# A change to a kernel

A Trainium2 kernel in raw Bass. Each change is traced through the code before it is run; then its result is given, and at the end why.

## The inputs

From the reference program:

~~~python
kernel_name = 'mk_dlrm_tower_d1_rec_r8_60fe41'
~~~

The reference program's inputs, by name, type and shape:

~~~text
dense_ctx: float32 [512, 16]
ids: int32 [512, 32]
tbl_0: float32 [12500, 64]
tbl_1: float32 [12500, 64]
tbl_2: float32 [12500, 64]
tbl_3: float32 [125000, 64]
tbl_4: float32 [1000, 64]
tbl_5: float32 [12500, 64]
tbl_6: float32 [1250, 64]
tbl_7: float32 [1000, 64]
tbl_8: float32 [1250, 64]
tbl_9: float32 [1250, 64]
tbl_10: float32 [12500, 64]
tbl_11: float32 [1000, 64]
tbl_12: float32 [1250, 64]
tbl_13: float32 [125000, 64]
tbl_14: float32 [125000, 64]
tbl_15: float32 [1000, 64]
tbl_16: float32 [1000, 64]
tbl_17: float32 [12500, 64]
tbl_18: float32 [12500, 64]
tbl_19: float32 [1000, 64]
tbl_20: float32 [12500, 64]
tbl_21: float32 [1000, 64]
tbl_22: float32 [1250, 64]
tbl_23: float32 [1000, 64]
tbl_24: float32 [1250, 64]
tbl_25: float32 [1250, 64]
tbl_26: float32 [1250, 64]
tbl_27: float32 [1000, 64]
tbl_28: float32 [1000, 64]
tbl_29: float32 [1250, 64]
tbl_30: float32 [1000, 64]
tbl_31: float32 [1000, 64]
W_top1: float32 [272, 512]
b_top1: float32 [512]
W_top2: float32 [512, 256]
b_top2: float32 [256]
W_top3: float32 [256, 1]
L0_rec_kernel: float32 [64, 496, 64]
L0_rec_W: float32 [256, 496]
L0_rec_b: float32 [256]
~~~

## The kernel

This version passes the check below.

~~~python
from contextlib import ExitStack
import concourse.bass as bass
from concourse import mybir
FIELDS, DIM = 32, 64
PAIRS = FIELDS * (FIELDS - 1) // 2
PAIR_SPLIT = 4
PBLOCK = PAIRS // PAIR_SPLIT
BATCH, ROWS = 512, 128
TILES = BATCH // ROWS
STEPS = TILES // 2
D1, CTX, H1, H2 = 256, 16, 512, 256
GROUP = 4
GROUPS = FIELDS // GROUP
MIXED_FROM = 5
SPLIT_FIELDS = [j for j in range(FIELDS) if j // GROUP >= MIXED_FROM and j % GROUP >= GROUP // 2]
WHOLE_FIELDS = [j for j in range(1, FIELDS) if j not in SPLIT_FIELDS]
MIXED_GROUPS = GROUPS - MIXED_FROM
ACT_SHARE = 0.47
POOL_UNITS = (21, 24, 27, 30, 33, 36, 39, 42)
EARLY_GATHERS = 16
POOL_LEVELS = (32, 16, 8)
POOL_LAG = 5
KCHUNK = 16 * DIM
RAW_BUFFERS = 3
def first_column(j):
    return sum(k for k in WHOLE_FIELDS if k < j and k % 2 == j % 2) * DIM
def first_split_column(j):
    return sum(k for k in SPLIT_FIELDS if k < j) * DIM
KCOLS = max(first_column(j) + j * DIM for j in WHOLE_FIELDS)
KCHUNKS = -(-KCOLS // KCHUNK)
SPLIT_COLS = first_split_column(FIELDS)
def cut_units():
    order = []
    for group in range(GROUPS):
        kinds = [], []
        for j in range(max(1, group * GROUP), (group + 1) * GROUP):
            parts = 1 if j <= 16 else 2 if j < FIELDS - 2 else 3
            edges = [j * c // parts for c in range(parts + 1)]
            kinds[j in SPLIT_FIELDS].extend((j, a, b - a) for a, b in zip(edges, edges[1:]))
        for c in range(max(map(len, kinds))):
            order += [kind[c] for kind in kinds if c < len(kind)]
    return order
UNITS_OF = cut_units()
UNITS = len(UNITS_OF)
SEED = 2 * UNITS
T_BUFFERS = 3
PRODUCT_BUFFERS = 8
assert UNITS % T_BUFFERS == 0 and UNITS % PRODUCT_BUFFERS == 0
TAIL_STAGES = 5
TAIL_PARTS = {14: (0, 0, 4), 19: (1, 0, 1), 20: (1, 1, 2), 24: (2, 0, 1), 25: (2, 1, 2), 27: (2, 2, 3),
              28: (2, 3, 4), 34: (3, 0, 1), 35: (3, 1, 2), 40: (4, 0, 1)}
TAIL_BLOCKS = (PAIR_SPLIT, D1 // 128, H1 // 128, H2 // 128, 1)
LAST_PIJ_AT = 46
LAST_PIJ_BLOCKS = PAIR_SPLIT - 1
def act_pairs(u):
    if u in POOL_UNITS:
        return 0
    pairs = [0 if v in POOL_UNITS else UNITS_OF[v][2] for v in range(u + 1)]
    share = round(sum(pairs) * ACT_SHARE) - round(sum(pairs[:u]) * ACT_SHARE)
    return min(max(1, share), max(1, UNITS_OF[u][2] - 1))
def sums_behind(u):
    own = [u - 1] if u > 1 and u - 1 not in POOL_UNITS else []
    pooled = [u - POOL_LAG] if u - POOL_LAG in POOL_UNITS else []
    return own + pooled + ([u] if u == UNITS - 1 else [])
DVE_ORDER = [v for u in range(UNITS) for v in sums_behind(u)]
ACT_ORDER = [u for u in range(UNITS) if u not in POOL_UNITS]
assert sorted(DVE_ORDER) == list(range(1, UNITS)) and POOL_LAG < PRODUCT_BUFFERS
def summed(order, u):
    if u < 0:
        return summed(order, u + UNITS) - len(order)
    while u >= 0 and u not in order:
        u -= 1
    return order.index(u) + 1 if u >= 0 else 0
ROWS_AT = {2: 3, 6: 4, 14: 5, 21: 6, 29: 7, 37: 0, 41: 1, 45: 2}
FIRST_ROWS_AT = {0: 1, 3: 2, 7: 3, 9: 4, 14: 5, 21: 6, 29: 7, 37: 0, 41: 1, 45: 2}
NEXT_TILE_FROM = 37
ROWS_LAG = 2
ROW_SLOTS = 4
def in_last_pij(v):
    j, i0, _ = UNITS_OF[v]
    return j * (j - 1) // 2 + i0 < LAST_PIJ_BLOCKS * PBLOCK
def begins_group(u):
    group = UNITS_OF[u][0] // GROUP
    return group if u == 0 or UNITS_OF[u - 1][0] // GROUP != group else None
def in_slot(group):
    return [g for g in range(MIXED_FROM, GROUPS) if g % 2 == group % 2]
def rows_at(eng, step, h, u, do, lag=0):
    group, first = ROWS_AT.get(u - lag), FIRST_ROWS_AT.get(u - lag)
    if h == 0 and group != first:
        if first is not None:
            with eng.If(step < 1):
                do(step, h, first)
        if group is not None:
            with eng.If(step > 0):
                do(step, h, group)
    elif group is not None and u - lag < NEXT_TILE_FROM:
        do(step, h, group)
    elif group is not None and h == 0:
        do(step, 1, group)
    elif group is not None:
        with eng.If(step < STEPS - 1):
            do(step + 1, 0, group)
def units_through(group):
    if group < 0:
        return units_through(group + GROUPS) - UNITS
    return sum(j // GROUP <= group for j, *_ in UNITS_OF)
SPLIT_AHEAD = 3
SPLIT_LAG = 1
SPLIT_AT = {3 * c: j for c, j in enumerate(SPLIT_FIELDS[SPLIT_AHEAD:])}
def build(nc, tables, ids, k_cols, k_twice, w_pairs, b_pairs, ctx_t, w1, b1, w2, b2, w3, y):
    f32, f32r, i32 = mybir.dt.float32, mybir.dt.float32r, mybir.dt.int32
    ALU, ACT, AX = mybir.AluOpType, mybir.ActivationFunctionType, mybir.AxisListType
    ctx = ExitStack()
    with ctx:
        def sb(name, shape, dt=f32):
            return ctx.enter_context(nc.sbuf_tensor(name, shape, dt))
        def sem(name):
            return ctx.enter_context(nc.semaphore(name))
        k_sb = sb("k_sb", [128, KCOLS])
        ids_sb = sb("ids_sb", [ROWS, TILES + 1, FIELDS], i32)
        rows_id = [sb(f"rows_id{h}", [ROWS, FIELDS], i32) for h in range(2)]
        emb = [sb(f"emb{h}", [ROWS, FIELDS * DIM]) for h in range(2)]
        emb_t = [[sb(f"emb_t{s}{p}", [128, GROUP // 2 * ROWS]) for p in range(2)] for s in range(ROW_SLOTS)]
        emb_parts = [[sb(f"emb_parts{s}{p}", [128, 2, ROWS], f32r) for p in range(2)] for s in range(2)]
        k_raw = [sb(f"k_raw{r}", [128, (FIELDS - 1) * DIM]) for r in range(RAW_BUFFERS)]
        k_split = sb("k_split", [128, SPLIT_COLS], f32r)
        product = [sb(f"product{g}", [ROWS, 16, DIM]) for g in range(PRODUCT_BUFFERS)]
        pij = [sb(f"pij{h}", [ROWS, PAIRS]) for h in range(2)]
        pij_t = sb("pij_t", [PBLOCK, PAIR_SPLIT, ROWS])
        z_t = sb("z_t", [128, D1 // 128, ROWS])
        h1_t = sb("h1_t", [128, H1 // 128, ROWS])
        h2_t = sb("h2_t", [128, H2 // 128, ROWS])
        y_row = sb("y_row", [1, ROWS + BATCH])
        ident = sb("ident", [128, 128])
        w_pairs_sb = sb("w_pairs_sb", [PBLOCK, PAIR_SPLIT, D1])
        b_pairs_sb = sb("b_pairs_sb", [128, D1 // 128])
        ctx_sb = sb("ctx_sb", [CTX, ROWS + BATCH])
        w1z_sb = sb("w1z_sb", [128, D1 // 128, H1])
        w1c_sb = sb("w1c_sb", [CTX, H1])
        b1_sb = sb("b1_sb", [128, H1 // 128])
        w2_sb = sb("w2_sb", [128, H1 // 128, H2])
        b2_sb = sb("b2_sb", [128, H2 // 128])
        w3_sb = sb("w3_sb", [128, H2 // 128])
        t_ps = [ctx.enter_context(nc.psum_tensor(f"t_ps{p}", [ROWS, 16, DIM], f32))
                for p in range(T_BUFFERS)]
        emb_ps = ctx.enter_context(nc.psum_tensor("emb_ps", [128, 512], f32))
        tail_ps = ctx.enter_context(nc.psum_tensor("tail_ps", [128, 512], f32))
        ids_loaded = sem("ids_loaded")
        ids_copied = sem("ids_copied")
        gathered = [[sem(f"gathered{h}_{g}") for g in range(GROUPS)] for h in range(2)]
        k_loaded = [sem(f"k_loaded{c}") for c in range(KCHUNKS)]
        raw_loaded = [sem(f"raw_loaded{r}") for r in range(RAW_BUFFERS)]
        k_hi_ready = sem("k_hi_ready")
        k_split_ready = sem("k_split_ready")
        pool_added = sem("pool_added")
        weights_loaded = sem("weights_loaded")
        zeroed = sem("zeroed")
        ident_ready = sem("ident_ready")
        emb_in_psum = sem("emb_in_psum")
        emb_copied = sem("emb_copied")
        emb_split = sem("emb_split")
        rows_doubled = [sem(f"rows_doubled{s}") for s in range(2)]
        t_ready = sem("t_ready")
        product_ready = sem("product_ready")
        act_summed = sem("act_summed")
        dve_summed = sem("dve_summed")
        tail_mm = sem("tail_mm")
        tail_out = sem("tail_out")
        last_mm = sem("last_mm")
        last_act = sem("last_act")
        last_dve = sem("last_dve")
        y_stored = sem("y_stored")
        gathers_begun = sem("gathers_begun")
        WEIGHTS = [(w_pairs_sb[:, :, :], w_pairs), (b_pairs_sb[:, :], b_pairs),
                   (w1z_sb[:, :, :], w1[0:D1, :].rearrange("(c p) o -> p c o", p=128)),
                   (ctx_sb[:, :], ctx_t), (w1c_sb[:, :], w1[D1:D1 + CTX, :]), (b1_sb[:, :], b1),
                   (w2_sb[:, :, :], w2.rearrange("(c p) o -> p c o", p=128)),
                   (b2_sb[:, :], b2), (w3_sb[:, :], w3)]
        banks = [emb_ps[:, 0:ROWS]]
        banks += [t_ps[c // 2][:, c % 2 * 8:c % 2 * 8 + ROWS // DIM, :].rearrange("p a e -> p (a e)") for c in range(6)]
        banks += [tail_ps[:, 0:ROWS]]
        z_ps, h1_ps, h2_ps = banks[0:2], banks[2:6], banks[6:8]
        assert len(z_ps) == D1 // 128 and len(h1_ps) == H1 // 128 and len(h2_ps) == H2 // 128
        block = ctx.enter_context(nc.Block())
        @block.sync
        def _(sp):
            sp.dma_start(ids_sb[:, 0:TILES, :], ids.rearrange("(t b) f -> b t f", b=ROWS)).then_inc(ids_loaded, 16)
            for c in range(KCHUNKS):
                if c >= 1:
                    sp.wait_ge(gathered[0][min(c - 1, GROUPS - 2)], 16 * GROUP)
                cols = slice(c * KCHUNK, min((c + 1) * KCHUNK, KCOLS))
                sp.dma_start(k_sb[:, cols], k_cols[:, cols]).then_inc(k_loaded[c], 16)
            with sp.Fori(0, STEPS) as step:
                for h in range(2):
                    for c in range(MIXED_GROUPS):
                        slot = (MIXED_FROM + c) % 2
                        sp.wait_ge(emb_split, SEED + (step * 2 + h) * MIXED_GROUPS + c + 1)
                        for p in range(2):
                            own, other = slice(p * DIM, (p + 1) * DIM), slice((1 - p) * DIM, (2 - p) * DIM)
                            parts = emb_parts[slot][p]
                            sp.dma_start(parts[other, :, :].bitcast(f32), parts[own, :, :].bitcast(f32))\
                              .then_inc(rows_doubled[slot], 16)
                        if h == 0 and c == 0:
                            with sp.If(step < 1):
                                for to, of in WEIGHTS:
                                    sp.dma_start(to, of).then_inc(weights_loaded, 16)
            sp.wait_ge(last_act, 7)
            sp.dma_start(y, y_row[:, ROWS:ROWS + BATCH]).then_inc(y_stored, 16)
            sp.wait_ge(y_stored, 16)
        @block.gpsimd
        def _(pool):
            pool.memset(ident[:, :], 0.0).then_inc(ident_ready, 1)
            pool.wait_ge(ident_ready, 1)
            pool.affine_select(out=ident[:, :], in_=ident[:, :], compare_op=ALU.not_equal, fill=1.0,
                               base=0, pattern=[[-1, 128]], channel_multiplier=1).then_inc(ident_ready, 1)
            pool.wait_ge(ids_loaded, 16)
            def begin_gathers(step, h):
                pool.wait_ge(product_ready, SEED + (step * 2 + h - 1) * UNITS)
                pool.tensor_copy(rows_id[h][:, :], ids_sb[:, bass.ds(step * 2 + h, 1), :]
                                 if not isinstance(step, int) else ids_sb[:, step * 2 + h, :])\
                    .then_inc(ids_copied, 1)
                pool.wait_ge(ids_copied, step * 2 + h + 1)
                pool.sem_inc(gathers_begun, 1)
            def gather(h, fields):
                for f in fields:
                    pool.indirect_dma_start(
                        emb[h][:, f * DIM:(f + 1) * DIM], None, tables[f],
                        bass.IndirectOffsetOnAxis(rows_id[h][:, f:f + 1], 0),
                    ).then_inc(gathered[h][f // GROUP], 16)
            def add_products(step, h, u):
                tile, n = step * 2 + h, UNITS_OF[u][2]
                pool.wait_ge(product_ready, SEED + tile * UNITS + u + 1)
                for c, left in enumerate(POOL_LEVELS):
                    begun = (tile * len(POOL_UNITS) + POOL_UNITS.index(u)) * len(POOL_LEVELS) + c
                    terms = product[u % PRODUCT_BUFFERS]
                    if c > 0:
                        pool.wait_ge(pool_added, begun)
                    pool.tensor_tensor(terms[:, 0:n, 0:left], terms[:, 0:n, 0:left],
                                       terms[:, 0:n, left:2 * left], ALU.add).then_inc(pool_added, 1)
            def gather_next(step, h, fields):
                if h == 0:
                    gather(1, fields)
                else:
                    with pool.If(step < STEPS - 1):
                        gather(0, fields)
            begin_gathers(0, 0)
            gather(0, range(FIELDS))
            with pool.Fori(0, STEPS) as step:
                for h in range(2):
                    if h == 0:
                        begin_gathers(step, 1)
                    else:
                        with pool.If(step < STEPS - 1):
                            begin_gathers(step + 1, 0)
                    gather_next(step, h, range(EARLY_GATHERS))
                    each = (FIELDS - EARLY_GATHERS) // len(POOL_UNITS)
                    for c, u in enumerate(POOL_UNITS):
                        add_products(step, h, u)
                        gather_next(step, h, range(EARLY_GATHERS + c * each, EARLY_GATHERS + (c + 1) * each))
        @block.tensor
        def _(pe):
            pe.wait_ge(ident_ready, 2)
            pe.wait_ge(zeroed, 2 * ROW_SLOTS + 1)
            def transpose_rows(step, h, group):
                pe.wait_ge(emb_copied, SEED + (step * 2 + h) * GROUPS + group)
                splits = max(0, group - MIXED_FROM)
                pe.wait_ge(emb_split, SEED + (step * 2 + h) * MIXED_GROUPS + splits)
                pe.wait_ge(gathered[h][group], (step + 1) * 16 * GROUP)
                for m in range(GROUP // 2):
                    at = (group * GROUP + 2 * m) * DIM
                    done = pe.transpose(emb_ps[:, m * ROWS:(m + 1) * ROWS], emb[h][:, at:at + 2 * DIM], ident[:, :])
                done.then_inc(emb_in_psum, 1)
            def tail(tile, before, stage, first, end):
                if first == 0:
                    pe.wait_ge(tail_out, SEED + tile * TAIL_STAGES + stage)
                if stage == 0:
                    pe.wait_ge(dve_summed, SEED + tile * len(DVE_ORDER))
                    pe.wait_ge(act_summed, SEED + tile * len(ACT_ORDER))
                    for c in range(first, end):
                        done = pe.transpose(tail_ps[0:PBLOCK, c * ROWS:(c + 1) * ROWS],
                                            pij[before][:, c * PBLOCK:(c + 1) * PBLOCK], ident[:, :])
                if stage == 1:
                    pe.wait_ge(weights_loaded, 16 * len(WEIGHTS))
                    for o in range(first, end):
                        for c in range(PAIR_SPLIT):
                            done = pe.matmul(tail_ps[:, o * ROWS:(o + 1) * ROWS],
                                             w_pairs_sb[:, c, o * 128:(o + 1) * 128], pij_t[:, c, :],
                                             start=c == 0, stop=c == PAIR_SPLIT - 1)
                if stage == 2:
                    for o in range(first, end):
                        for c in range(D1 // 128):
                            pe.matmul(tail_ps[:, o * ROWS:(o + 1) * ROWS],
                                      w1z_sb[:, c, o * 128:(o + 1) * 128], z_t[:, c, :],
                                      start=c == 0, stop=False)
                        done = pe.matmul(tail_ps[:, o * ROWS:(o + 1) * ROWS],
                                         w1c_sb[:, o * 128:(o + 1) * 128],
                                         ctx_sb[:, bass.ds(tile * ROWS, ROWS)],
                                         start=False, stop=True)
                if stage == 3:
                    for o in range(first, end):
                        for c in range(H1 // 128):
                            done = pe.matmul(tail_ps[:, o * ROWS:(o + 1) * ROWS],
                                             w2_sb[:, c, o * 128:(o + 1) * 128], h1_t[:, c, :],
                                             start=c == 0, stop=c == H1 // 128 - 1)
                if stage == 4:
                    for c in range(H2 // 128):
                        done = pe.matmul(tail_ps[0:1, 0:ROWS], w3_sb[:, c:c + 1], h2_t[:, c, :],
                                         start=c == 0, stop=c == H2 // 128 - 1)
                if end == TAIL_BLOCKS[stage]:
                    done.then_inc(tail_mm, 1)
            transpose_rows(0, 0, 0)
            with pe.Fori(0, STEPS) as step:
                for h in range(2):
                    for u, (j, i0, n) in enumerate(UNITS_OF):
                        rows_at(pe, step, h, u, transpose_rows)
                        group = begins_group(u)
                        if group is not None:
                            pe.wait_ge(emb_copied, SEED + (step * 2 + h) * GROUPS + group + 1)
                            if group >= MIXED_FROM:
                                slot = in_slot(group)
                                doubled = (step * 2 + h) * len(slot) + slot.index(group) + 1
                                pe.wait_ge(rows_doubled[group % 2], doubled * 32)
                        pe.wait_ge(product_ready, SEED + (step * 2 + h) * UNITS + u + 1 - T_BUFFERS)
                        banks = [(a, min(8, n - a)) for a in range(0, n, 8)]
                        place = j % GROUP // 2
                        if j in WHOLE_FIELDS:
                            at = first_column(j) + i0 * DIM
                            for c in range(at // KCHUNK, (at + n * DIM - 1) // KCHUNK + 1):
                                pe.wait_ge(k_loaded[c], 16)
                            for a, w in banks:
                                done = pe.matmul(t_ps[u % T_BUFFERS][:, a:a + w, :],
                                                 emb_t[j // GROUP % ROW_SLOTS][j % 2][:, place * ROWS:(place + 1) * ROWS],
                                                 k_sb[:, at + a * DIM:at + (a + w) * DIM],
                                                 start=True, stop=True)
                        else:
                            at = first_split_column(j) + i0 * DIM
                            pe.wait_ge(k_split_ready, SPLIT_FIELDS.index(j) + 1)
                            for part in range(2):
                                for a, w in banks:
                                    done = pe.matmul(t_ps[u % T_BUFFERS][:, a:a + w, :],
                                                     emb_parts[j // GROUP % 2][j % 2][:, part, :],
                                                     k_split[:, at + a * DIM:at + (a + w) * DIM],
                                                     start=part == 0, stop=part == 1)
                        done.then_inc(t_ready, 1)
                        if u in TAIL_PARTS:
                            tail(step * 2 + h, 1 - h, *TAIL_PARTS[u])
            pe.wait_ge(tail_out, SEED + TILES * TAIL_STAGES)
            early = [max(c for c, v in enumerate(order) if in_last_pij(v)) + 1 for order in (DVE_ORDER, ACT_ORDER)]
            pe.wait_ge(dve_summed, SEED + (TILES - 1) * len(DVE_ORDER) + early[0])
            pe.wait_ge(act_summed, SEED + (TILES - 1) * len(ACT_ORDER) + early[1])
            def transpose_pij(c):
                return pe.transpose(tail_ps[0:PBLOCK, c * ROWS:(c + 1) * ROWS],
                                    pij[1][:, c * PBLOCK:(c + 1) * PBLOCK], ident[:, :])
            def add_z(c):
                for o in range(D1 // 128):
                    done = pe.matmul(z_ps[o], w_pairs_sb[:, c, o * 128:(o + 1) * 128],
                                     pij_t[:, c, :], start=c == 0, stop=c == PAIR_SPLIT - 1)
                return done
            for c in range(LAST_PIJ_BLOCKS):
                done = transpose_pij(c)
            done.then_inc(last_mm, 1)
            pe.wait_ge(last_act, 1)
            pe.wait_ge(product_ready, SEED + TILES * UNITS - T_BUFFERS + 1)
            for c in range(LAST_PIJ_BLOCKS):
                add_z(c)
            pe.wait_ge(dve_summed, SEED + TILES * len(DVE_ORDER))
            pe.wait_ge(act_summed, SEED + TILES * len(ACT_ORDER))
            transpose_pij(LAST_PIJ_BLOCKS).then_inc(last_mm, 1)
            pe.wait_ge(last_act, 2)
            add_z(LAST_PIJ_BLOCKS).then_inc(last_mm, 1)
            pe.wait_ge(product_ready, SEED + TILES * UNITS)
            for o in range(H1 // 128):
                pe.matmul(h1_ps[o], w1c_sb[:, o * 128:(o + 1) * 128], ctx_sb[:, TILES * ROWS:(TILES + 1) * ROWS],
                          start=True, stop=False)
            pe.wait_ge(last_act, 3)
            pe.wait_ge(last_dve, 1)
            for o in range(H1 // 128):
                for c in range(D1 // 128):
                    done = pe.matmul(h1_ps[o], w1z_sb[:, c, o * 128:(o + 1) * 128], z_t[:, c, :],
                                     start=False, stop=c == D1 // 128 - 1)
                done.then_inc(last_mm, 1)
            for c in range(H1 // 128):
                if c % 2 == 0:
                    pe.wait_ge(last_act, 4 + c // 2)
                else:
                    pe.wait_ge(last_dve, 2 + c // 2)
                for o in range(H2 // 128):
                    done = pe.matmul(h2_ps[o], w2_sb[:, c, o * 128:(o + 1) * 128], h1_t[:, c, :],
                                     start=c == 0, stop=c == H1 // 128 - 1)
            done.then_inc(last_mm, 1)
            for c in range(H2 // 128):
                if c % 2 == 0:
                    pe.wait_ge(last_act, 6)
                else:
                    pe.wait_ge(last_dve, 4)
                done = pe.matmul(emb_ps[0:1, 0:ROWS], w3_sb[:, c:c + 1], h2_t[:, c, :],
                                 start=c == 0, stop=c == H2 // 128 - 1)
            done.then_inc(last_mm, 1)
        @block.vector
        def _(dve):
            for s in range(ROW_SLOTS):
                for p in range(2):
                    dve.memset(emb_t[s][p][(1 - p) * DIM:(2 - p) * DIM, :], 0.0).then_inc(zeroed, 1)
            dve.memset(pij[1][:, :], 0.0).then_inc(zeroed, 1)
            def sum_products(step, h, u):
                j, i0, n = UNITS_OF[u]
                tile, n = step * 2 + h, n - act_pairs(u)
                terms = product[u % PRODUCT_BUFFERS][:, 0:n, :]
                if u in POOL_UNITS:
                    done = (tile * len(POOL_UNITS) + POOL_UNITS.index(u) + 1) * len(POOL_LEVELS)
                    dve.wait_ge(pool_added, done)
                    terms = product[u % PRODUCT_BUFFERS][:, 0:n, 0:POOL_LEVELS[-1]]
                dve.wait_ge(product_ready, SEED + tile * UNITS + u + 1)
                q = j * (j - 1) // 2 + i0
                dve.tensor_reduce(pij[h][:, q:q + n], terms, AX.X, ALU.add).then_inc(dve_summed, 1)
            def split_kernel(j):
                c, at = SPLIT_FIELDS.index(j), first_split_column(j)
                dve.wait_ge(k_hi_ready, c + 1)
                low = k_split[DIM:2 * DIM, at:at + j * DIM]
                dve.tensor_tensor(low, k_raw[c % RAW_BUFFERS][DIM:2 * DIM, 0:j * DIM],
                                  low.bitcast(f32), ALU.subtract).then_inc(k_split_ready, 1)
            def split_rows(step, h, group):
                if group < MIXED_FROM:
                    return
                dve.wait_ge(emb_copied, SEED + (step * 2 + h) * GROUPS + group + 1)
                for p in range(2):
                    parts, own = emb_parts[group % 2][p], slice(p * DIM, (p + 1) * DIM)
                    done = dve.tensor_tensor(parts[own, 1, :], emb_ps[own, ROWS:2 * ROWS],
                                             parts[own, 0, :].bitcast(f32), ALU.subtract)
                done.then_inc(emb_split, 1)
            for j in SPLIT_FIELDS[:SPLIT_AHEAD]:
                split_kernel(j)
            with dve.Fori(0, STEPS) as step:
                for h in range(2):
                    dve.wait_ge(tail_mm, SEED + (step * 2 + h - 1) * TAIL_STAGES + 1)
                    for u, (j, i0, n) in enumerate(UNITS_OF):
                        tile, before = step * 2 + h, u - PRODUCT_BUFFERS
                        dve.wait_ge(t_ready, SEED + tile * UNITS + u + 1)
                        dve.wait_ge(act_summed, SEED + tile * len(ACT_ORDER) + summed(ACT_ORDER, before))
                        dve.wait_ge(dve_summed, SEED + tile * len(DVE_ORDER) + summed(DVE_ORDER, before))
                        dve.tensor_tensor(
                            product[u % PRODUCT_BUFFERS][:, 0:n, :], t_ps[u % T_BUFFERS][:, 0:n, :],
                            emb[h][:, i0 * DIM:(i0 + n) * DIM].rearrange("p (i e) -> p i e", e=DIM),
                            ALU.mult).then_inc(product_ready, 1)
                        if ROWS_AT.get(u - ROWS_LAG, 0) >= MIXED_FROM or FIRST_ROWS_AT.get(u - ROWS_LAG, 0) >= MIXED_FROM:
                            rows_at(dve, step, h, u, split_rows, ROWS_LAG)
                        for v in sums_behind(u):
                            sum_products(step, h, v)
                        if h == 0 and u - SPLIT_LAG in SPLIT_AT:
                            with dve.If(step < 1):
                                split_kernel(SPLIT_AT[u - SPLIT_LAG])
            dve.wait_ge(last_mm, 3)
            dve.wait_ge(weights_loaded, 16 * len(WEIGHTS))
            dve.tensor_scalar(z_t[:, 1, :], z_ps[1], b_pairs_sb[:, 1:2], None, ALU.add)\
               .then_inc(last_dve, 1)
            for c in range(1, H1 // 128, 2):
                dve.wait_ge(last_mm, 4 + c)
                dve.tensor_scalar(h1_t[:, c, :], h1_ps[c], b1_sb[:, c:c + 1], 0.0, ALU.add, ALU.max)\
                   .then_inc(last_dve, 1)
            dve.wait_ge(last_mm, 8)
            dve.tensor_scalar(h2_t[:, 1, :], h2_ps[1], b2_sb[:, 1:2], 0.0, ALU.add, ALU.max)\
               .then_inc(last_dve, 1)
        @block.scalar
        def _(act):
            def load_raw(c):
                at, cols = first_split_column(SPLIT_FIELDS[c]), SPLIT_FIELDS[c] * DIM
                act.dma_start(k_raw[c % RAW_BUFFERS][:, 0:cols], k_twice[:, at:at + cols])\
                   .then_inc(raw_loaded[c % RAW_BUFFERS], 16)
            for c in range(RAW_BUFFERS):
                load_raw(c)
            for s in (product_ready, act_summed, dve_summed, t_ready, emb_copied, emb_split, tail_mm, tail_out):
                act.nop().then_inc(s, SEED)
            def copy_rows(step, h, group):
                tile = step * 2 + h
                act.wait_ge(emb_in_psum, tile * GROUPS + group + 1)
                held = group - ROW_SLOTS
                if group >= MIXED_FROM:
                    slot = in_slot(group)
                    held = max(held, group - 2 if group != slot[0] else slot[-1] - GROUPS)
                act.wait_ge(t_ready, SEED + tile * UNITS + units_through(held))
                for p in range(2):
                    own = slice(p * DIM, (p + 1) * DIM)
                    wholes = ROWS if group >= MIXED_FROM else 2 * ROWS
                    done = act.copy(emb_t[group % ROW_SLOTS][p][own, 0:wholes], emb_ps[own, 0:wholes])
                    if group >= MIXED_FROM:
                        done = act.copy(emb_parts[group % 2][p][own, 0, :], emb_ps[own, ROWS:2 * ROWS])
                done.then_inc(emb_copied, 1)
            def split_kernel(j):
                c, at = SPLIT_FIELDS.index(j), first_split_column(j)
                act.wait_ge(raw_loaded[c % RAW_BUFFERS], 16 * (c // RAW_BUFFERS + 1))
                act.copy(k_split[:, at:at + j * DIM], k_raw[c % RAW_BUFFERS][:, 0:j * DIM]).then_inc(k_hi_ready, 1)
                if 1 <= c <= len(SPLIT_FIELDS) - RAW_BUFFERS:
                    act.wait_ge(k_split_ready, c)
                    load_raw(c + RAW_BUFFERS - 1)
            def sum_products(step, h, u):
                j, i0, n = UNITS_OF[u]
                act.wait_ge(product_ready, SEED + (step * 2 + h) * UNITS + u + 1)
                q = j * (j - 1) // 2 + i0
                for i in range(n - act_pairs(u), n):
                    terms = product[u % PRODUCT_BUFFERS][:, i, :]
                    done = act.activation(terms, terms, ACT.Copy, accum_out=pij[h][:, q + i:q + i + 1])
                done.then_inc(act_summed, 1)
            def tail(tile, stage):
                act.wait_ge(tail_mm, SEED + tile * TAIL_STAGES + stage + 1)
                if stage == 0:
                    done = act.copy(pij_t[:, :, :].rearrange("q c b -> q (c b)"), tail_ps[0:PBLOCK, :])
                if stage == 1:
                    act.wait_ge(weights_loaded, 16 * len(WEIGHTS))
                    for o in range(D1 // 128):
                        done = act.activation(z_t[:, o, :], tail_ps[:, o * ROWS:(o + 1) * ROWS],
                                              ACT.Identity, bias=b_pairs_sb[:, o:o + 1])
                if stage == 2:
                    for o in range(H1 // 128):
                        done = act.activation(h1_t[:, o, :], tail_ps[:, o * ROWS:(o + 1) * ROWS],
                                              ACT.Relu, bias=b1_sb[:, o:o + 1])
                if stage == 3:
                    for o in range(H2 // 128):
                        done = act.activation(h2_t[:, o, :], tail_ps[:, o * ROWS:(o + 1) * ROWS],
                                              ACT.Relu, bias=b2_sb[:, o:o + 1])
                if stage == 4:
                    done = act.copy(y_row[:, bass.ds(tile * ROWS, ROWS)] if not isinstance(tile, int) else
                                    y_row[:, tile * ROWS:(tile + 1) * ROWS], tail_ps[0:1, 0:ROWS])
                done.then_inc(tail_out, 1)
            for j in SPLIT_FIELDS[:SPLIT_AHEAD]:
                split_kernel(j)
            copy_rows(0, 0, 0)
            with act.Fori(0, STEPS) as step:
                for h in range(2):
                    for u, (j, i0, n) in enumerate(UNITS_OF):
                        if h == 0 and u in SPLIT_AT:
                            with act.If(step < 1):
                                split_kernel(SPLIT_AT[u])
                        rows_at(act, step, h, u, copy_rows)
                        if h == 1 and u == LAST_PIJ_AT:
                            with act.If(step > STEPS - 2):
                                act.wait_ge(last_mm, 1)
                                act.copy(pij_t[:, 0:LAST_PIJ_BLOCKS, :].rearrange("q c b -> q (c b)"),
                                         tail_ps[0:PBLOCK, 0:LAST_PIJ_BLOCKS * ROWS]).then_inc(last_act, 1)
                        if u not in POOL_UNITS:
                            sum_products(step, h, u)
                        if u in TAIL_PARTS:
                            stage, _, end = TAIL_PARTS[u]
                            if end == TAIL_BLOCKS[stage]:
                                tail(step * 2 + h, stage)
            act.wait_ge(last_mm, 2)
            act.copy(pij_t[:, LAST_PIJ_BLOCKS, :], tail_ps[0:PBLOCK, LAST_PIJ_BLOCKS * ROWS:]).then_inc(last_act, 1)
            act.wait_ge(last_mm, 3)
            act.activation(z_t[:, 0, :], z_ps[0], ACT.Identity, bias=b_pairs_sb[:, 0:1])\
               .then_inc(last_act, 1)
            for c in range(0, H1 // 128, 2):
                act.wait_ge(last_mm, 4 + c)
                act.activation(h1_t[:, c, :], h1_ps[c], ACT.Relu, bias=b1_sb[:, c:c + 1]).then_inc(last_act, 1)
            act.wait_ge(last_mm, 8)
            act.activation(h2_t[:, 0, :], h2_ps[0], ACT.Relu, bias=b2_sb[:, 0:1]).then_inc(last_act, 1)
            act.wait_ge(last_mm, 9)
            act.copy(y_row[:, TILES * ROWS:], emb_ps[0:1, 0:ROWS]).then_inc(last_act, 1)
def kernel(dense_ctx, ids, W_top1, b_top1, W_top2, b_top2, W_top3, L0_rec_kernel, L0_rec_W, L0_rec_b,
           **tbl):
    import numpy as np
    import concourse.bacc as bacc
    from concourse.bass_utils import run_bass_kernel_spmd
    def columns(v):
        return np.ascontiguousarray(np.asarray(v).reshape(-1, 128).T)
    i, j = np.triu_indices(FIELDS, k=1)
    number = {(int(a), int(b)): p for p, (a, b) in enumerate(zip(i, j))}
    order = [number[a, b] for b in range(FIELDS) for a in range(b)]
    kern = np.asarray(L0_rec_kernel)[:, order, :].reshape(DIM, PAIRS * DIM)
    k_cols = np.zeros((128, KCOLS), kern.dtype)
    for f in WHOLE_FIELDS:
        at, q, half = first_column(f), f * (f - 1) // 2 * DIM, f % 2 * DIM
        k_cols[half:half + DIM, at:at + f * DIM] = kern[:, q:q + f * DIM]
    split = [kern[:, f * (f - 1) // 2 * DIM:f * (f + 1) // 2 * DIM] for f in SPLIT_FIELDS]
    k_twice = np.concatenate([np.concatenate(split, axis=1)] * 2)
    w_pairs = np.asarray(L0_rec_W)[:, order].T.reshape(PAIR_SPLIT, PBLOCK, D1).transpose(1, 0, 2)
    ctx_t = np.zeros((CTX, ROWS + BATCH), np.asarray(dense_ctx).dtype)
    ctx_t[:, ROWS:] = np.asarray(dense_ctx).T
    arrays = {f"tbl_{f}": np.asarray(tbl[f"tbl_{f}"]) for f in range(FIELDS)}
    arrays |= {
        "ids": np.asarray(ids), "k_cols": k_cols, "k_twice": k_twice, "w_pairs": np.ascontiguousarray(w_pairs),
        "b_pairs": columns(L0_rec_b), "ctx_t": ctx_t,
        "w1": np.asarray(W_top1), "b1": columns(b_top1), "w2": np.asarray(W_top2),
        "b2": columns(b_top2), "w3": columns(W_top3),
    }
    nc = bacc.Bacc("TRN2", target_bir_lowering=False, num_devices=1)
    given = {name: nc.dram_tensor(name, a.shape, mybir.dt.from_np(a.dtype), kind="ExternalInput").ap()
             for name, a in arrays.items()}
    y = nc.dram_tensor("y", (1, BATCH), mybir.dt.float32, kind="ExternalOutput").ap()
    tables = [given.pop(f"tbl_{f}") for f in range(FIELDS)]
    build(nc, tables, *given.values(), y)
    got = run_bass_kernel_spmd(nc, [arrays], core_ids=[0])
    return got.results[0]["y"].reshape(BATCH, 1)
~~~

## The check

Each version is built for the chip and then run in the instruction-level simulator with its race detector on. The run must end, and the outputs must be finite and agree with the reference within bounds. A version can fail by a data race, a semaphore race, a deadlock, NaN or inf, wrong values, a read of memory that it has not written, or a refusal by the build. The simulator fills memory that was never written with NaN and refuses most reads of bytes that still belong to an earlier tile. The race detector takes semaphore waits and drains, with what follows from them, as order. Queue order serves between TensorE's matmuls and transposes, except in the row-tile case below; on another engine it does not order a compute instruction's write after an earlier compute instruction's read, whatever the distance. It also counts as data races, when nothing orders them, two engines on one PSUM bank and 32-partition quadrant, reads included; two matmuls from different row tiles of one tiling mode into one bank and quadrant; and two Pool instructions in which different Q7 cores both read or both write the same 16 partitions, the cores being counted from each operand's start partition. A wait on an engine's compute instruction covers its earlier compute instructions. Most reads of SBUF or PSUM bytes last written under another tensor's name are refused, padding included.

## Change 1, to the kernel above

~~~diff
--- before.py
+++ after.py
@@ -11,11 +11,11 @@
 D1, CTX, H1, H2 = 256, 16, 512, 256
 GROUP = 4
 GROUPS = FIELDS // GROUP
-MIXED_FROM = 5
+MIXED_FROM = 6
 SPLIT_FIELDS = [j for j in range(FIELDS) if j // GROUP >= MIXED_FROM and j % GROUP >= GROUP // 2]
 WHOLE_FIELDS = [j for j in range(1, FIELDS) if j not in SPLIT_FIELDS]
 MIXED_GROUPS = GROUPS - MIXED_FROM
-ACT_SHARE = 0.47
+ACT_SHARE = 0.48
 POOL_UNITS = (21, 24, 27, 30, 33, 36, 39, 42)
 EARLY_GATHERS = 16
 POOL_LEVELS = (32, 16, 8)
~~~

### Trace

1. Hunk, line one: `MIXED_FROM` 5 → 6 changes `SPLIT_FIELDS`, `WHOLE_FIELDS`, `MIXED_GROUPS`, `k_sb`, `k_split`, unit order, `emb_parts` slots, and the counts on `emb_split`, `rows_doubled`, `k_split_ready` and `k_hi_ready`. Line two: `ACT_SHARE` 0.47 → 0.48 changes how many pairs `act_pairs` gives ScalarE, hence the ranges of `pij` written by each engine.

2. Shapes. `SPLIT_FIELDS` becomes 26, 27, 30, 31 and `MIXED_GROUPS` is 2. Odd whole fields sum to 169 + 29 = 198, so `KCOLS` = 12672 (was 11200), and `KCHUNKS` = 13. `SPLIT_COLS` = 114 · 64 = 7296 (was 10176). Per partition `k_sb` gains 5888 bytes and `k_split` loses 11520, so space shrinks.

3. Units. Parts per field do not depend on the split: 16 + 26 + 6 = 48, divisible by 3 and 8, so both asserts hold. Groups cover units 0-2, 3-6, 7-10, 11-14, 15-21, 22-29, 30-37 and 38-47. Only the order inside group 5 changes, to 20a, 20b, 21a, 21b, 22a, 22b, 23a, 23b. Largest n stays within 16.

4. `ACT_SHARE`: can DVE get an empty reduction? `min(max(1, share), max(1, UNITS_OF[u][2] - 1))` leaves it at least one pair for every unit from 1 on, and unit 0 is absent from `DVE_ORDER`. Both engines use the same function, so ranges stay disjoint and complete.

5. Kernel splitting. `SPLIT_AT` = {0: 31}. ScalarE's c = 1 waits `k_split_ready` 1, then runs `load_raw(3)` into buffer 0. DVE's first split needs only `k_hi_ready` 1, given by c = 0, so no cycle arises, and the DVE wait also covers ScalarE's earlier read. Field 31 waits `raw_loaded[0]` at 32, which the second load supplies.

6. Group 5 is now whole: `wholes` is 2 * ROWS, so `emb_t[1]` receives all 256 columns, and fields 22 and 23 read place 1. `held` = 1 protects the slot from group 1's readers. This is closed by `act.wait_ge(t_ready, ... units_through(held))`.

7. `emb_parts`: group 6 uses slot 0 and group 7 slot 1, each once per tile. PE waits (tile + 1) · 32 and SP adds two DMAs of 16 per group, so the counts agree. Group 7's `held` is max(3, -1) = 3, a group of the current tile, which lies after the previous tile's readers of slot 1.

8. When do the splits happen on DVE? The guard `ROWS_AT.get(u - ROWS_LAG, 0) >= MIXED_FROM` now first holds at u = 23 (21 → group 6); group 5, formerly split at u = 16, returns at `if group < MIXED_FROM`. So the first `emb_split` increment above SEED comes after `product` of unit 23, which needs `t_ready` at SEED + 24.

9. What else hangs on that first split? SP's loop waits `emb_split` at SEED + 1 for c = 0, issues the doubling DMAs, and only then, under `if h == 0 and c == 0` and `step < 1`, issues the nine `WEIGHTS` loads. No other line increments `weights_loaded`. Does somebody need the weights before unit 23?

10. PE tile 0: `TAIL_PARTS[19]` = (1, 0, 1), so after unit 19's `t_ready` increment, `tail` with stage 1 runs. It is not guarded by step, and reaches `pe.wait_ge(weights_loaded, 16 * len(WEIGHTS))`, a wait for 144. `t_ready` then stands at SEED + 20. PE has yet to issue even the group 6 transposes, which sit at its u = 21.

11. Is the previous wait met? Stage 0 at u = 14 reads the zeroed `pij[1]`; its `tail_out` comes from ScalarE at u = 14 after `tail_mm`, so PE does arrive at the weights wait. With the old constant, DVE's group 5 split sat at u = 16, needing `t_ready` SEED + 17 and group 5 transposes at PE u = 14, both before 19. That is the ordering now lost.

12. The cycle: PE at 19 waits for the weights; SP waits for `emb_split` SEED + 1; DVE cannot pass u = 20 since `t_ready` is SEED + 20, so never reaches 23; `t_ready` only grows through PE. ScalarE, whose stage 1 needs PE's `tail_mm`, stops too. Pool's gathers touch none of these semaphores.

13. Weighing: space, slots, counts and buffer protection close. The cycle in step 12 holds on every schedule in the first tile, before any output is written. The forecast is a deadlock.

Verdict before the run: it deadlocks (chance of passing: 2 in 100).

### Result

The version deadlocked.

~~~text
DeadlockException: Deadlock detected!
simulate(): machine quiescent with 30 timeline(s) still parked — deadlock:
  core 0 I-1098: parked on SemWait { wait: SyncWait { sync_type: semaphore, id: 137, ant_name: Some("weights_loaded"), wait_mode: sem_ge_imm, wait_value: Some(144), wait_reg: None }, receive_overhead_ns: 29 }
  core 0 I-2246: parked on SemWait { wait: SyncWait { sync_type: semaphore, id: 145, ant_name: Some("t_ready"), wait_mode: sem_ge_reg, wait_value: None, wait_reg: Some("DVE_tmp_2242") }, receive_overhead_ns: 11 }
  core 0 I-313: parked on SemWait { wait: SyncWait { sync_type: semaphore, id: 146, ant_name: Some("product_ready"), wait_mode: sem_ge_reg, wait_value: None, wait_reg: Some("Pool_tmp_310") }, receive_overhead_ns: 35 }
  core 0 I-3534: parked on SemWait { wait: SyncWait { sync_type: semaphore, id: 146, ant_name: Some("product_ready"), wait_mode: sem_ge_reg, wait_value: None, wait_reg: Some("Activation_tmp_3531") }, receive_overhead_ns: 8 }
[cut]
~~~

## Trying a fix

Steps 8 to 12 found it. The message's `weights_loaded` wait for 144 is PE's stage 1 wait; the parked `t_ready` and `product_ready` waits follow from it. `MIXED_FROM = 6` sets it off. The nine loads need issuing without `emb_split`, so they move ahead of SP's loop.

~~~diff
--- before.py
+++ after.py
@@ -191,4 +191,6 @@
                 cols = slice(c * KCHUNK, min((c + 1) * KCHUNK, KCOLS))
                 sp.dma_start(k_sb[:, cols], k_cols[:, cols]).then_inc(k_loaded[c], 16)
+            for to, of in WEIGHTS:
+                sp.dma_start(to, of).then_inc(weights_loaded, 16)
             with sp.Fori(0, STEPS) as step:
                 for h in range(2):
@@ -201,8 +203,4 @@
                             sp.dma_start(parts[other, :, :].bitcast(f32), parts[own, :, :].bitcast(f32))\
                               .then_inc(rows_doubled[slot], 16)
-                        if h == 0 and c == 0:
-                            with sp.If(step < 1):
-                                for to, of in WEIGHTS:
-                                    sp.dma_start(to, of).then_inc(weights_loaded, 16)
             sp.wait_ge(last_act, 7)
             sp.dma_start(y, y_row[:, ROWS:ROWS + BATCH]).then_inc(y_stored, 16)
~~~

SP now issues the weights after waits on `gathered[0]` alone, and Pool's first gathers need no product. Nine increments of 16 still give 144, once, and every reader of the weights follows that wait. PE can pass unit 19 and DVE can reach its split at 23. No space is added. The remaining risk is a fault hidden behind the deadlock in the two-group slots or the shorter split list, whose counts and buffer protection close on recount. Chance of passing: 93 in 100.

The patched version passed the check.

The pass confirms that the deadlock went with SP's order of issue, and the check found no second fault in the slots, counts or shorter split list. The version was not run on a chip. The patch cures the fault and keeps both changed constants. It gives up holding the weight loads behind the first group split, so they may now be in flight beside tile 0's gathers of group 7; SP's own waits on `gathered[0]` have seen groups 0 to 6 land.

## Why change 1 failed

The deciding rule is one of order: an in-order stream issues nothing behind an unmet wait, even work that has nothing to do with that wait. Before the change, `FIRST_ROWS_AT[14] = 5` brought the first split at DVE u = 16, ahead of PE's first need for the weights at u = 19.

A chip would hang too: the Trainium skill's "Debugging Trainium Hangs" lists an unsatisfiable set of semaphore waits as a cause of hangs. Chip run: not run.

The trace in hindsight. The trace's forecast of a deadlock was right. Steps 8 to 12 decided it and found the true cycle.

Step 8, false: "group 5, formerly split at u = 16, returns at `if group < MIXED_FROM`". At u = 16 the outer guard compares 5 >= 6 and fails, so `rows_at` is not called.

Step 12, false reason: "ScalarE, whose stage 1 needs PE's `tail_mm`, stops too". Its stage 1 comes after `sum_products` of unit 20, where it already waits for `product_ready` SEED + 21. Step 12 also leaves out that Pool parks on `product_ready`, for unit 21 by the code.

The first run settles that the cycle is met. The patched version ran to the end with both constants in place, which bears out that space, slots, counts and buffer protection close, as steps 2 to 7 found.

To carry over. When a change moves an increment that an in-order stream awaits, list all that the stream issues behind that wait, related to it or not, and check that the increment can come before any of that work is awaited on its own path.
